# A change to a kernel

A Trainium2 kernel in raw Bass. Each change is traced through the code before it is run; then its result is given, and at the end why.

## The inputs

The reference program's inputs, by name, type and shape:

~~~text
dense_ctx: float32 [1024, 16]
ids: int32 [1024, 50]
tbl_0: float32 [1250, 300]
tbl_1: float32 [1250, 300]
tbl_2: float32 [1250, 300]
tbl_3: float32 [1000, 300]
tbl_4: float32 [1250, 300]
tbl_5: float32 [1250, 300]
tbl_6: float32 [1000, 300]
tbl_7: float32 [12500, 300]
tbl_8: float32 [1000, 300]
tbl_9: float32 [12500, 300]
tbl_10: float32 [1250, 300]
tbl_11: float32 [1000, 300]
tbl_12: float32 [1250, 300]
tbl_13: float32 [1000, 300]
tbl_14: float32 [1250, 300]
tbl_15: float32 [1250, 300]
tbl_16: float32 [1250, 300]
tbl_17: float32 [1000, 300]
tbl_18: float32 [12500, 300]
tbl_19: float32 [12500, 300]
tbl_20: float32 [1250, 300]
tbl_21: float32 [12500, 300]
tbl_22: float32 [1250, 300]
tbl_23: float32 [1250, 300]
tbl_24: float32 [1250, 300]
tbl_25: float32 [12500, 300]
tbl_26: float32 [1250, 300]
tbl_27: float32 [1000, 300]
tbl_28: float32 [1250, 300]
tbl_29: float32 [1250, 300]
tbl_30: float32 [1000, 300]
tbl_31: float32 [1250, 300]
tbl_32: float32 [1000, 300]
tbl_33: float32 [1000, 300]
tbl_34: float32 [1000, 300]
tbl_35: float32 [1000, 300]
tbl_36: float32 [1250, 300]
tbl_37: float32 [1250, 300]
tbl_38: float32 [1250, 300]
tbl_39: float32 [1000, 300]
tbl_40: float32 [1000, 300]
tbl_41: float32 [1000, 300]
tbl_42: float32 [1000, 300]
tbl_43: float32 [1000, 300]
tbl_44: float32 [1000, 300]
tbl_45: float32 [1000, 300]
tbl_46: float32 [1000, 300]
tbl_47: float32 [1000, 300]
tbl_48: float32 [1000, 300]
tbl_49: float32 [1000, 300]
r_label_embedding: float32 [1024, 200, 300]
W_top1: float32 [216, 512]
b_top1: float32 [512]
W_top2: float32 [512, 256]
b_top2: float32 [256]
W_top3: float32 [256, 1]
L0_rec_w1: float32 [300, 8]
L0_rec_b1: float32 [8]
L0_rec_w2: float32 [8, 1]
L0_rec_w3: float32 [300, 8]
L0_rec_b3: float32 [8]
L0_rec_w4: float32 [8, 1]
L0_rec_w5: float32 [600, 300]
L0_rec_b5: float32 [300]
L0_rec_w6: float32 [300, 300]
L0_rec_b6: float32 [300]
L0_rec_w7: float32 [44850, 300]
L0_rec_b7: float32 [300]
L0_rec_w8: float32 [600, 300]
L0_rec_b8: float32 [300]
L0_rec_v: float32 [300, 4]
~~~

## The kernel

This version passes the check below. Parts that the changes do not touch are left out, as marked.

~~~python
import concourse.bass as bass
import numpy as np
from concourse import mybir
BATCH, FEATS, EMB, KEYS = 1024, 50, 300, 200
DENSE, HID1, HID2, RANK, ATT = 16, 512, 256, 4, 8
VOCAB = [1250, 1250, 1250, 1000, 1250, 1250, 1000, 12500, 1000, 12500, 1250, 1000, 1250, 1000, 1250,
         1250, 1250, 1000, 12500, 12500, 1250, 12500, 1250, 1250, 1250, 12500, 1250, 1000, 1250, 1250,
# ... lines 8 to 21 stand in the diff
TILES_C = WIN + LEFT
KT = GROUPS * TILES_C
NPAIR = (KT + 1) // 2
H2W = EMB + 100
NEARBY = 8
ORDER = []
for n_ in range(WIN):
# ... lines 29 to 52 stand in the diff
    return 64 * t + 32 * s + e
def feature(c, s, t, e):
    return 150 * s + BLK * c + SUB * t + e
def split_index(n):
# ... lines 57 to 82 left out
    one = np.zeros((P, WIN), np.float32)
# ... lines 84 to 86 left out
    both = np.zeros((P, LEFT, 2, P), np.float32)
# ... lines 88 to 101 left out
SLOT = slots()
# ... lines 103 to 105 left out
    at = [SLOT[t] for t in active(s)]
# ... lines 107 to 123 left out
PAIR_BEGIN = [s for s in range(NSTEP) if s % KT % 2 == 0]
PAIR_END = [min(b + 1, b // KT * KT + KT - 1) for b in PAIR_BEGIN]
SPLIT_PAIRS = [q for q, b in enumerate(PAIR_BEGIN)
               if b >= FROM and len(active(b)) == len(active(PAIR_END[q])) == NS]
SPLIT_STEP = [False] * NSTEP
for q_ in SPLIT_PAIRS:
    SPLIT_STEP[PAIR_BEGIN[q_]:PAIR_END[q_] + 1] = [True] * (PAIR_END[q_] + 1 - PAIR_BEGIN[q_])
SPLIT_SUM = [sum(SPLIT_STEP[:s_ + 1]) for s_ in range(NSTEP)]
def is_split(s):
    return SPLIT_STEP[s]
def split_steps(s):
    return SPLIT_SUM[s]
# ... lines 136 to 144 stand in the diff
        while s in taken or tile_of(s + 1 + LA)[1] == "left":
            s += 1
        taken.add(s)
        at[key] = s
        return s
    split_at = {}
    for t in range(1, BT):
        n = 2 * t + 3
        s = BEGIN[n] - 1
        for u in range(TAIL):
            s = place(("tail", t, u), max(s + 1, BEGIN[n] + u * BESIDE[n] // 10))
            if u == H_UNITS - 1:
                h_at = s
# ... lines 158 to 164 stand in the diff
        assert s < JOIN[t] - LA, (t, s, JOIN[t])
    for u in range(TAIL - H_UNITS):
        place(("tail", 0, H_UNITS + u), 3 * u)
    dots, fin = {}, {}
    s, t, done, credit = 0, 0, 0, 0.0
    zend = {}
    while t < BT:
        if t not in fin and s >= END[t] + 1 and (t == 0 or s > zend[t - 1]):
            a = place(("fin", t, 0), s)
            fin[t] = a + 2
        if t in fin and s > fin[t]:
# ... lines 176 to 181 left out
            if done == KEYS:
# ... lines 183 to 186 left out
                t, done = t + 1, 0
# ... lines 188 to 203 left out
for s_, (t_, a_, b_) in DOTS.items():
    for k_ in range(a_, b_):
        if k_ % ZK == ZK - 1:
            CHUNK_AT[t_ * ZT + k_ // ZK] = s_
def beside(s):
    for n in range(2, 18):
        if BEGIN[n] <= s < BEGIN[n] + BESIDE[n]:
            return n, s - BEGIN[n], BESIDE[n]
# ... lines 212 to 219 stand in the diff
    ctx = ExitStack()
    with ctx:
        top = 16512
        def sb(name, shape, dt=f32, at=None):
            nonlocal top
            size = 4 * int(np.prod(shape[1:]))
            size = -(-size // 32) * 32
            if at is None:
                at = top
                top += size
            ends[name] = at + size
            return nc.alloc_sbuf_tensor_at(name, shape, dt, offset=at)
        ends = {}
        def sem(name):
            return ctx.enter_context(nc.semaphore(name))
        ids = sb("ids", [P, BT * 2 * XT], i32)
        offs = sb("offs", [P, XT], i32)
        idx = sb("idx", [P, 2, XT], i32)
        gate = sb("gate", [P, KT])
# ... lines 239 to 251 stand in the diff
        w7 = sb("w7", [P, WS, 2, EMB])
        full = sb("full", [P, NF, NS * P])
        bsel = sb("bsel", [P, 2, NS * P])
        bt1 = sb("bt1", [P, HID1 // P])
        bt2 = sb("bt2", [P, HID2 // P])
# ... lines 257 to 274 stand in the diff
        wv = sb("wv", [P, 2, XW])
        zc = sb("zc", [P, BT, KEYS + DENSE], at=small)
        wt1 = sb("wt1", [108, 2, HID1], at=ends["zc"])
        wt2 = sb("wt2", [P, HID1 // P, HID2], at=ends["wt1"])
        y1 = sb("y1", [P, HID1 // P, P], at=ends["wt2"])
        y2 = sb("y2", [P, HID2 // P, P], at=ends["y1"])
        zT = sb("zT", [108, 2, P], at=ends["y2"])
# ... lines 282 to 297 stand in the diff
        w1row = sb("w1row", [ATT, 2, XW], at=ends["w2rep"])
        assert ends["w1row"] <= ends["bsel"] and ends["stage"] <= ends["wins"]
        ps = ctx.enter_context(nc.psum_tensor("ps", [P, 8, 512], f32))
        att_in = sem("att_in")
# ... lines 302 to 304 left out
        x_in = [[sem(f"x_in{s}_{b}") for b in range(NXB)] for s in range(2)]
        w7_in = [sem(f"w7_in{g}") for g in range(WS)]
        le_in = [sem(f"le_in{g}") for g in range(ZR)]
# ... lines 308 to 310 left out
        init_done = sem("init_done")
# ... lines 312 to 314 left out
        g_step = sem("g_step")
# ... lines 316 to 318 left out
        att_step = sem("att_step")
        ew_done = sem("ew_done")
        pm_done = sem("pm_done")
        pooled = sem("pooled")
# ... lines 323 to 339 left out
        def cols(n, m):
            return slice(n * P, (n + m) * P)
        block = ctx.enter_context(nc.Block())
# ... lines 343 to 356 stand in the diff
            def load_w7(n):
                if n >= WS:
                    if n - WS in SPLIT_PAIRS:
                        r = SPLIT_PAIRS.index(n - WS)
                        if on_pool(r):
                            sp.wait_ge(low_w7_pool, low_counts(r)[0])
                        else:
                            sp.wait_ge(low_w7_dve, low_counts(r)[1])
                    else:
                        sp.wait_ge(summed, PAIR_END[n - WS] + 1)
                kp = PAIR_BEGIN[n] % KT // 2
                sp.dma_start(w7[:, n % WS, :, :].rearrange("p k u -> p (k u)"), t_w7[kp, :, :]
                             ).then_inc(w7_in[n % WS], 16)
            def load_le(c):
                if c >= ZR:
                    sp.wait_ge(zdone, c - ZR + 1)
                else:
                    sp.wait_ge(pooled, 2 * BT * NXB)
                t, a = divmod(c, ZT)
                sp.dma_start(le[:, c % ZR, :, :].rearrange("p k u -> p (k u)"),
                             t_le[t * P:(t + 1) * P, a * ZK * EMB:(a + 1) * ZK * EMB]).then_inc(le_in[c % ZR], 16)
# ... lines 378 to 380 left out
            for s in range(-LA - ahead, LOOPS):
# ... lines 382 to 384 left out
                if s == first_le:
                    sp.wait_ge(unit_ev, UNIT["tail", BT - 1, TAIL - 1] + 1)
                    sp.dma_start(wt1[:, :, :], t_wt1).then_inc(dense_in, 16)
                    sp.dma_start(wt2[:, :, :], t_wt2).then_inc(dense_in, 16)
                    sp.dma_start(zc[:, :, KEYS:], t_dense.rearrange("(t p) c -> p t c", p=P)).then_inc(dense_in, 16)
# ... lines 390 to 392 left out
                for t in range(BT):
                    if s == UNIT_AT["top", t, TOP - 1] + 1:
                        sp.wait_ge(unit_ev, UNIT["top", t, TOP - 1] + 1)
                        sp.dma_start(out[:, t * P:(t + 1) * P], yrow[:, t % 2, :]).then_inc(y_out[t % 2], 16)
            for t in range(BT):
                if UNIT_AT["top", t, TOP - 1] + 1 >= LOOPS:
                    sp.wait_ge(unit_ev, UNIT["top", t, TOP - 1] + 1)
                    sp.dma_start(out[:, t * P:(t + 1) * P], yrow[:, t % 2, :]).then_inc(y_out[t % 2], 16)
            for n in range(2):
                sp.wait_ge(y_out[n], BT // 2 * 16)
        @block.gpsimd
        def _(pool):
            nc.gpsimd.memset(ones[:, :], 1.0).then_inc(init_done, 1)
# ... lines 406 to 412 stand in the diff
                    pool.wait_ge(pooled, (n - 2) * NXB + 1)
                nc.gpsimd.tensor_tensor(idx[:, slot, :], ids[:, n * XT:(n + 1) * XT], offs[:, :],
                                        ALU.add).then_inc(idx_ready, 1)
                pool.wait_ge(idx_ready, n + 1)
# ... lines 417 to 423 stand in the diff
                        ).then_inc(x_in[slot][b], 16)
            def low_part(p):
                n = len(active(p)) * P
                pool.wait_ge(high, split_steps(p))
                if split_steps(p) > NH:
                    pool.wait_ge(summed, p - NH + 1)
                nc.gpsimd.tensor_tensor(crossL[:, p % NH, 0:n], full[:, p % NF, 0:n],
                                        crossH[:, p % NH, 0:n].bitcast(f32), ALU.subtract).then_inc(low, 1)
            def low_weights(r):
                m = SPLIT_PAIRS[r]
# ... lines 434 to 436 left out
            for s in range(-LA, NSTEP):
                if s + LA < NSTEP and is_split(s + LA):
                    low_part(s + LA)
                for r, m in enumerate(SPLIT_PAIRS):
                    if PAIR_BEGIN[m] - 2 == s and on_pool(r):
                        low_weights(r)
        @block.vector
        def _(dve):
            def scores(n, ts):
                slot = n % 2
# ... lines 447 to 454 stand in the diff
                        last = nc.vector.scalar_tensor_tensor(
                            junkv[:, 2 * ((t + slot) % 2) + head, :], x[:, slot, t, 0:EMB], 1.0,
# ... lines 457 to 496 stand in the diff
                sv = hs[:, :, :].rearrange("p c (t s e) -> p (c t) s e", t=2, s=2)
                nc.vector.tensor_tensor(sv[:, :, :, SUB:2 * SUB], hv, sv[:, :, :, 0:SUB],
                                        ALU.subtract).then_inc(hs_low, 1)
            def products(p):
                c, kind, m = tile_of(p)
                dve.wait_ge(spread_i, p + 1)
                if p >= NF:
                    if is_split(p - NF):
                        dve.wait_ge(low, split_steps(p - NF))
                    else:
                        dve.wait_ge(summed, p - NF + 1)
# ... lines 508 to 529 left out
            def key_scores(t, a, b):
                for k in range(a, b):
                    c = t * ZT + k // ZK
                    if k == 0:
                        dve.wait_ge(out8_mm, t + 1)
                        if t == 0:
                            dve.wait_ge(unit_ev, UNIT["tail", BT - 1, TAIL - 1] + 1)
                    if k % ZK == 0:
                        dve.wait_ge(le_in[c % ZR], (c // ZR + 1) * 16)
                    last = nc.vector.scalar_tensor_tensor(
                        le[:, c % ZR, k % ZK, :], le[:, c % ZR, k % ZK, :], 1.0, ps[:, OUT8, 0:EMB],
# ... lines 541 to 548 stand in the diff
            dve.wait_ge(g_step, 1)
# ... lines 550 to 563 stand in the diff
                if s + LA < NSTEP:
                    products(s + LA)
                for r, m in enumerate(SPLIT_PAIRS):
                    if PAIR_BEGIN[m] - 2 == s and not on_pool(r):
                        low_weights(r)
                if beside(s):
                    n, i, size = beside(s)
                    if n < 2 * BT:
                        if i < size - 2:
                            scores(n, share(XT, size - 2, i))
                        if i == size - 3:
# ... lines 575 to 583 stand in the diff
                if s in DOTS:
                    key_scores(*DOTS[s])
        @block.scalar
        def _(act):
# ... lines 588 to 597 stand in the diff
                                         accum_out=absum[:, t:t + 1]).then_inc(abs_done, 1)
            def exp_scores(n):
                act.wait_ge(score_step, (n + 1) * XT)
                if n > 0:
                    act.wait_ge(ew_done, n)
                for head in range(2):
                    last = nc.scalar.activation(es[:, head, :], score[:, head, :], ACT.Exp,
                                                bias=wv[:, head, EMB:XW])
                last.then_inc(es_done, 1)
# ... lines 607 to 617 stand in the diff
                                     ACT.Copy, scale=rsum[:, n % 2:n % 2 + 1]).then_inc(q_done, 1)
            def tail_unit(t, j):
                blocks = ps[0:CH, MISC, 0:3 * P].rearrange("p (c b) -> p c b", c=3)
# ... lines 621 to 630 stand in the diff
                    last = nc.scalar.activation(hT, blocks, ACT.Copy)
                elif j == 4:
                    last = nc.scalar.activation(f6[:, :], rows, ACT.Copy)
                elif j == 5:
                    last = nc.scalar.activation(featT, blocks, ACT.Copy)
                else:
                    last = nc.scalar.activation(out8[:, t, :], rows, ACT.Copy)
                last.then_inc(unit_ev, 1)
            def high_half(t):
# ... lines 640 to 646 stand in the diff
            def join_unit(t, j):
                act.wait_ge(unit_mm, UNIT["join", t, j] + 1)
                if j == 0 and BEFORE[t] is not None:
                    act.wait_ge(spread_i, END[BEFORE[t]])
                    act.wait_ge(product, END[BEFORE[t]])
                slot = SLOT[t]
                blocks = ps[:, MISC, :].rearrange("p (c b) -> p c b", b=P)
                if j == 0:
                    last = nc.scalar.activation(hT2[:, slot, 0:4, :], blocks, ACT.Copy)
# ... lines 656 to 663 left out
            def fin_unit(t):
# ... lines 665 to 667 left out
                nc.scalar.activation(featT, ps[0:CH, MISC, 0:3 * P].rearrange("p (c b) -> p c b", c=3),
                                     ACT.Copy).then_inc(unit_ev, 1)
            def top_unit(t, j):
                act.wait_ge(unit_mm, UNIT["top", t, j] + 1)
# ... lines 672 to 678 left out
                else:
                    dst, b_, n = ((y1, bt1, HID1 // P), (y2, bt2, HID2 // P))[j - 1]
                    for c in range(n):
                        last = nc.scalar.activation(dst[:, c, :], ps[:, MISC, c * P:(c + 1) * P], ACT.Relu,
                                                    bias=b_[:, c:c + 1])
# ... lines 684 to 693 left out
            def left_rows(p):
# ... lines 695 to 699 left out
                nc.scalar.activation(bsel[:, m % 2, 0:n], ps[:, MISC, 0:n], ACT.Copy).then_inc(unit_ev, 1)
            def high_part(p):
                n = len(active(p)) * P
                act.wait_ge(product, p + 1)
                if split_steps(p) > NH:
                    act.wait_ge(summed, p - NH + 1)
                elif split_steps(p) == 1:
                    act.wait_ge(pooled, 2 * BT * NXB)
                nc.scalar.activation(crossH[:, p % NH, 0:n], full[:, p % NF, 0:n], ACT.Copy).then_inc(high, 1)
            def high_weights(r):
                m = SPLIT_PAIRS[r]
                act.wait_ge(w7_in[m % WS], (m // WS + 1) * 16)
                if r >= HS:
                    act.wait_ge(summed, PAIR_END[SPLIT_PAIRS[r - HS]] + 1)
                elif r == 0:
                    act.wait_ge(pooled, 2 * BT * NXB)
                nc.scalar.activation(w7H[:, r % HS, :, :], w7[:, m % WS, :, :], ACT.Copy).then_inc(high_w7, 1)
            def f7_rows(t):
                act.wait_ge(summed, END[t])
                nc.scalar.activation(h2[:, t, 0:EMB], ps[:, ACC + SLOT[t], 0:EMB], ACT.Copy).then_inc(f7_out, 1)
            act.wait_ge(stage_in, 16)
            nc.scalar.activation(pick[:, :], stage[:, :], ACT.Copy).then_inc(picked, 1)
            act.wait_ge(wv_mm, 1)
            nc.scalar.activation(wv[:, :, :], ps[:, 0:2, 0:XW], ACT.Copy).then_inc(wv_ready, 1)
# ... lines 724 to 740 left out
            act.wait_ge(g_step, 2)
            for s in range(-LA, LOOPS):
# ... lines 743 to 751 left out
                if beside(s):
                    n, i, size = beside(s)
# ... lines 754 to 759 left out
                    if i == size - 1 and 2 < n <= 2 * BT:
                        normalise(n - 1)
                for t in range(1, BT):
# ... lines 763 to 765 left out
                    unit(*key)
                for t in range(BT):
                    if END[t] == s:
# ... lines 769 to 790 stand in the diff
            def transposes(src):
                for c in range(3):
# ... lines 793 to 816 stand in the diff
            def join_unit(t, j):
                ready(UNIT["join", t, j])
                if j == 0:
                    pe.wait_ge(hs_low, t + 1)
                for n in range(4):
                    b = 4 * j + n
                    if b < 3 * GROUPS:
                        if b < GROUPS:
                            src = hs[:, b, :]
                        else:
                            w = (BLK * (b - GROUPS) + BLK) % EMB
                            src = h2[:, t, w:w + P]
                        last = nc.tensor.transpose(ps[:, MISC, n * P:(n + 1) * P], src, ident[:, :])
                last.then_inc(unit_mm, 1)
            def fin_unit(t):
                ready(UNIT["fin", t, 0])
                pe.wait_ge(f7_out, t + 1)
                transposes(h2[:, t, 0:EMB]).then_inc(unit_mm, 1)
            def finish_out8(t):
                pe.wait_ge(unit_ev, UNIT["fin", t, 0] + 1)
                if t > 0:
# ... lines 838 to 844 stand in the diff
                ready(UNIT["top", t, j])
                if j == 0:
                    pe.wait_ge(zdone, (t + 1) * ZT)
                    pe.wait_ge(dense_in, 48)
                    for c in range(2):
                        last = nc.tensor.transpose(ps[0:108, MISC, c * P:(c + 1) * P],
                                                   zc[:, t, c * 108:(c + 1) * 108], ident[:, :])
                elif j == TOP - 1:
                    for k in range(HID2 // P):
                        last = nc.tensor.matmul(ps[0:1, MISC, 0:P], wt3[:, k:k + 1], y2[:, k, :],
# ... lines 855 to 871 left out
            def features(p):
# ... lines 873 to 876 left out
                if kind == "left":
                    ready(UNIT["left", p, 0])
                    lhs = pick[:, WIN + (2 * m + 1) * P:WIN + (2 * m + 2) * P]
# ... lines 880 to 883 left out
                    lhs = pick[:, WIN + 2 * m * P:WIN + (2 * m + 1) * P]
                else:
                    col = pick[:, m:m + 1]
                    lhs = bass.AP(col.tensor, col.offset, [col.ap[0], [0, P]])
                if p >= 2:
                    pe.wait_ge(product, p - 1)
                for n, at, w in runs(p):
                    last = nc.tensor.matmul(ps[:, ABANK + p % 2, cols(n, w)].rearrange("p (t b) -> p t b", b=P),
                                            lhs, hT2[:, at, c, :], start=True, stop=True)
                last.then_inc(spread_i, 1)
            def add(s):
                tiles = active(s)
                for t in tiles:
                    if JOIN[t] == s:
                        if BEFORE[t] is not None:
# ... lines 899 to 905 stand in the diff
                    r = SPLIT_PAIRS.index(m)
                    if s == PAIR_BEGIN[m]:
                        if on_pool(r):
# ... lines 909 to 918 left out
                    for n, t in enumerate(tiles):
                        last = nc.tensor.matmul(ps[:, ACC + SLOT[t], 0:EMB], crossL[:, s % NH, cols(n, 1)], wh,
                                                start=False, stop=(s == END[t] - 1))
                else:
                    if s == PAIR_BEGIN[m]:
                        pe.wait_ge(w7_in[m % WS], (m // WS + 1) * 16)
                    pe.wait_ge(product, s + 1)
                    for n, t in enumerate(tiles):
                        last = nc.tensor.matmul(ps[:, ACC + SLOT[t], 0:EMB], full[:, s % NF, cols(n, 1)],
# ... lines 928 to 936 stand in the diff
            for j in range(JOINS):
                join_unit(0, j)
            pe.wait_ge(picked, 1)
            for s in range(-LA, LOOPS):
                if s + LA < NSTEP:
                    features(s + LA)
                if 0 <= s < NSTEP:
                    add(s)
                for key in UNITS_OF.get(s, ()):
                    unit(*key)
                if s in FIN_AT.values():
                    finish_out8(min(t for t in FIN_AT if FIN_AT[t] == s))
# ... lines 949 to 955 stand in the diff
    a = {k: np.asarray(v) for k, v in inputs.items()}
    i, j, ok = pair_indices()
    lo, hi = np.minimum(i, j), np.maximum(i, j)
    row = lo * EMB - lo * (lo + 1) // 2 + (hi - lo - 1)
    assert len(np.unique(row[ok])) == ok.sum() == EMB * (EMB - 1) // 2
    w7 = a["L0_rec_w7"][np.where(ok, row, 0)]
    w7[~ok] = 0
    w7 = w7.reshape(NPAIR, 2, P, EMB).transpose(0, 2, 1, 3).reshape(NPAIR, P, 2 * EMB)
    v = a["L0_rec_v"]
    def rows(index):
        r = v[index]
# ... lines 967 to 988 stand in the diff
        "bt2": a["b_top2"].reshape(HID2 // P, P).T,
# ... lines 990 to 996 stand in the diff
    named, args = {}, []
    for name, arr in arrays.items():
        arr = np.ascontiguousarray(arr)
        named[f"in_{name}"] = arr
        args.append(nc.dram_tensor(f"in_{name}", arr.shape, mybir.dt.from_np(arr.dtype), kind="ExternalInput").ap())
    args.append(nc.dram_tensor("out_y", (1, BATCH), mybir.dt.float32, kind="ExternalOutput").ap())
    build(nc, *args)
    r = _run(nc, [named], core_ids=[0])
    return r.results[0]["out_y"].reshape(BATCH, 1)
~~~

## The check

Each version is built for the chip and then run in the instruction-level simulator with its race detector on. The run must end, and the outputs must be finite and agree with the reference within bounds. A version can fail by a data race, a semaphore race, a deadlock, NaN or inf, wrong values, a read of memory that it has not written, or a refusal by the build. The simulator fills memory that was never written with NaN and refuses most reads of bytes that still belong to an earlier tile.

## Change 1, to the kernel above

~~~diff
--- before.py
+++ after.py
@@ -8,14 +8,17 @@
          1000, 1250, 1000, 1000, 1000, 1000, 1250, 1250, 1250, 1000] + [1000] * 10
 ROWS = sum(VOCAB)
 PAD = float(np.float32(-2 ** 32 + 1))
+LEAST = float(np.finfo(np.float32).min)
 P = 128
 BT = BATCH // P
 CH = EMB // 3
 HALF = P // 2
 XT = FEATS // 2
-XB = 5
-NXB = XT // XB
 XW = EMB + 1
+PARTS, PSAM = 4, 16
+ROUNDS = 6
+BLOCK = [0, 5, 9, 13, 17, 21, 25]
+NXB = len(BLOCK) - 1
 GROUPS, BLK, SUB = 5, 30, 15
 WIN = 2 * BLK
 LEFT = 11
@@ -29,24 +32,24 @@
     ORDER.append(("window", n_))
     if n_ % 5 == 4 and n_ // 5 < LEFT:
         ORDER.append(("left", n_ // 5))
-JOIN = [0, 82, 181, 216, 378, 445, 545, 579]
+JOIN = [0, 124, 200, 290, 364, 488, 564, 654]
 END = [j + KT for j in JOIN]
 NSTEP = max(END)
-FROM = 200
-LA = 4
-NF, NH = 6, 5
+FROM = 286
+LA = 6
+NF, NH = 6, 7
 NS = 4
 WS, HS = 4, 3
-GAP = 8
+GAP = 9
 ZK = 5
 ZT = KEYS // ZK
-ZR = 6
+ZR = 5
 Z_RATE = {4: 2.8, 3: 2.8, 2: 1.9, 1: 0.9, 0: 5.0}
 TAIL, TOP, JOINS = 7, 4, 4
 H_UNITS = 3
-ATT_STEPS = 6
+ATT_STEPS = 16
 ROWS_FIRST = 22
-BESIDE = {**{n_: 20 for n_ in range(2, 6)}, **{n_: 11 for n_ in range(6, 16)}, 16: 8, 17: 8}
+BESIDE = {2: 34, 3: 34, 4: 34, 5: 28, **{n_: 18 for n_ in range(6, 10)}, **{n_: 12 for n_ in range(10, 16)}, 16: 8, 17: 8}
 BEGIN = {n_: sum(BESIDE[a] for a in range(2, n_)) for n_ in range(2, 19)}
 ACC, POOLED, ABANK, OUT8, MISC = 0, 3, 4, 6, 7
 def row_of(s, t, e):
@@ -136,9 +139,10 @@
 def pair_at(s):
     return PAIR_BEGIN.index(s if s in PAIR_BEGIN else s - 1)
 def on_pool(r):
-    return r >= 0
+    return PAIR_BEGIN[SPLIT_PAIRS[r]] > END[0] and r % 4 != 3
 def low_counts(r):
-    return r + 1, 0
+    n = sum(on_pool(a) for a in range(r + 1))
+    return n, r + 1 - n
 def plan():
     taken, at = set(), {}
     def place(key, s):
@@ -158,7 +162,7 @@
         split_at[t] = h_at + 1
     for t in range(1, BT):
         prev = BEFORE[t]
-        s = max(split_at[t], END[prev] - LA if prev is not None else JOIN[t] - LA - 8)
+        s = max(split_at[t], END[prev] - LA if prev is not None else JOIN[t] - LA - 16)
         split_at[t] = s
         for u in range(JOINS):
             s = place(("join", t, u), s + 1)
@@ -212,8 +216,10 @@
     return None
 def share(total, parts, n):
     return range(total * n // parts, total * (n + 1) // parts)
+def block_of(t):
+    return max(t - 1, 0) // PARTS
 def build(nc, t_table, t_ids, t_offs, t_le, t_w7, t_vi, t_vj, t_att, t_w5, t_w6, t_w8, t_bias,
-          t_wt1, t_bt1, t_wt2, t_bt2, t_wt3, t_dense, t_ident, t_sel, t_pick, out):
+          t_wt1, t_bt1, t_wt2, t_bt2, t_wt3, t_dense, t_ident, t_sel, t_mask, t_pick, out):
     f32, f32r, i32 = mybir.dt.float32, mybir.dt.float32r, mybir.dt.int32
     ALU, ACT, AX = mybir.AluOpType, mybir.ActivationFunctionType, mybir.AxisListType
     from contextlib import ExitStack
@@ -239,13 +245,13 @@
         ident = sb("ident", [P, P])
         ones = sb("ones", [1, P])
         pick = sb("pick", [P, WIN + LEFT * 2 * P], f32r)
-        bias = sb("bias", [1, 4, EMB])
+        bias = sb("bias", [1, EMB])
         h2 = sb("h2", [P, BT, H2W])
         out8 = sb("out8", [P, BT, EMB])
-        w8 = sb("w8", [CH, 6, EMB])
-        qT = sb("qT", [CH, 3, 2, P])
-        hT = qT[:, :, 0, :]
-        featT = qT[:, :, 1, :]
+        w8 = sb("w8", [CH + 1, 6, EMB])
+        qT = sb("qT", [CH + 1, 3, 2, P])
+        hT = qT[0:CH, :, 0, :]
+        featT = qT[0:CH, :, 1, :]
         hs = sb("hs", [P, GROUPS, P])
         hT2 = sb("hT2", [P, NS, GROUPS, P], f32r)
         wins = sb("wins", [P, NS, 2 * GROUPS, P])
@@ -257,18 +263,20 @@
         wt3 = sb("wt3", [P, HID2 // P])
         big = top
         x = sb("x", [P, 2, XT, XW])
-        pm = sb("pm", [P, XT * 2 * HALF])
+        pm = sb("pm", [P, P + ROUNDS * PARTS * 2 * PSAM])
+        top += 10240
         crossH = sb("crossH", [P, NH, NS * P], f32r, at=big)
         crossL = sb("crossL", [P, NH, NS * P], f32r, at=ends["crossH"])
         w7H = sb("w7H", [P, HS, 2, EMB], f32r, at=ends["crossL"])
         w7L = sb("w7L", [P, HS, 2, EMB], f32r, at=ends["w7H"])
         le = sb("le", [P, ZR, ZK, EMB], at=ends["w7L"])
-        assert ends["le"] <= ends["pm"]
-        vi = pm[:, 0:KT * RANK]
-        vj = pm[:, KT * RANK:2 * KT * RANK]
+        assert ends["le"] <= top
+        spare = h2[:, :, :].rearrange("p t e -> p (t e)")
+        vi = spare[:, 0:KT * RANK]
+        vj = spare[:, KT * RANK:2 * KT * RANK]
         small = top
-        w5 = sb("w5", [CH, 6, EMB])
-        w6 = sb("w6", [CH, 3, EMB])
+        w5 = sb("w5", [CH + 1, 6, EMB])
+        w6 = sb("w6", [CH + 1, 3, EMB])
         junkv = sb("junkv", [P, 4, EMB])
         q = sb("q", [P, 2, EMB])
         f6 = sb("f6", [P, EMB])
@@ -282,16 +290,21 @@
         yrow = sb("yrow", [1, 2, P], at=ends["zT"])
         assert ends["yrow"] <= ends["wv"]
         junka = sb("junka", [P, EMB])
-        sel = sb("sel", [P, HALF])
+        sel = sb("sel", [P, HALF + PSAM])
+        mask = sb("mask", [P, 2, PARTS], i32)
         score = sb("score", [P, 2, XT])
         absum = sb("absum", [P, XT])
         iszero = sb("iszero", [P, XT], i32)
         padrow = sb("padrow", [P, XT])
         es = sb("es", [P, 2, XT])
         ew = sb("ew", [P, 2, XT])
-        mx = sb("mx", [P, 2])
-        mxo = sb("mxo", [P, 2])
-        negmax = sb("negmax", [P, 2])
+        mx = sb("mx", [P, 2, PARTS])
+        mxo = sb("mxo", [P, 2, PARTS])
+        lone = sb("lone", [P, 2])
+        lone_at = sb("lone_at", [P, 2, PARTS])
+        negmax = sb("negmax", [P, 2, PARTS])
+        neg_at = sb("neg_at", [P, 2, PARTS])
+        neg_lone = sb("neg_lone", [P, 2])
         rsum = sb("rsum", [P, 2])
         stage = sb("stage", [P, WIN + LEFT * 2 * P], at=ends["hT2"])
         w2rep = sb("w2rep", [ATT, 2, P], at=ends["full"])
@@ -343,14 +356,14 @@
         @block.sync
         def _(sp):
             for dst, src in ((ids[:, :], t_ids), (offs[:, :], t_offs), (w2rep[:, :, :], t_att[:, :, 0:P]),
-                             (w1row[:, :, :], t_att[:, :, P:P + XW]), (sel[:, :], t_sel),
-                             (ident[:, :], t_ident), (bias[:, :, :], t_bias)):
+                             (w1row[:, :, :], t_att[:, :, P:P + XW]), (sel[:, :], t_sel), (mask[:, :, :], t_mask),
+                             (ident[:, :], t_ident), (bias[:, :], t_bias)):
                 sp.dma_start(dst, src).then_inc(att_in, 16)
             sp.dma_start(stage[:, :], t_pick).then_inc(stage_in, 16)
-            sp.wait_ge(x_in[0][0], 16 * XB)
+            sp.wait_ge(x_in[0][0], 16 * BLOCK[1])
             sp.dma_start(vi, t_vi).then_inc(v_in, 16)
             sp.dma_start(vj, t_vj).then_inc(v_in, 16)
-            sp.wait_ge(x_in[0][NXB - 1], 16 * XB)
+            sp.wait_ge(x_in[0][NXB - 1], 16 * PARTS)
             for dst, src in ((w5[:, :, :], t_w5), (w6[:, :, :], t_w6), (w8[:, :, :], t_w8),
                              (bt1[:, :], t_bt1), (bt2[:, :], t_bt2), (wt3[:, :], t_wt3)):
                 sp.dma_start(dst, src).then_inc(const_in, 16)
@@ -406,7 +419,9 @@
             nc.gpsimd.memset(padrow[:, :], PAD).then_inc(init_done, 1)
             nc.gpsimd.memset(x[:, :, :, EMB:XW], 1.0).then_inc(init_done, 1)
             nc.gpsimd.memset(hs[:, :, :], 0.0).then_inc(init_done, 1)
-            pool.wait_ge(att_in, 7 * 16)
+            nc.gpsimd.memset(lone_at[:, :, :], LEAST).then_inc(init_done, 1)
+            nc.gpsimd.memset(neg_at[:, :, :], LEAST).then_inc(init_done, 1)
+            pool.wait_ge(att_in, 8 * 16)
             for n in range(2 * BT):
                 slot = n % 2
                 if n >= 2:
@@ -417,7 +432,7 @@
                 for b in range(NXB):
                     if n >= 2 and b:
                         pool.wait_ge(pooled, (n - 2) * NXB + b + 1)
-                    for t in range(XB * b, XB * (b + 1)):
+                    for t in range(BLOCK[b], BLOCK[b + 1]):
                         nc.gpsimd.indirect_dma_start(
                             out=x[:, slot, t, 0:EMB], out_offset=None, in_=t_table,
                             in_offset=bass.IndirectOffsetOnAxis(ap=idx[:, slot, t:t + 1], axis=0),
@@ -447,8 +462,9 @@
                 for t in ts:
                     if t == 0 and n > 0:
                         dve.wait_ge(es_done, n)
-                    if t % XB == 0:
-                        dve.wait_ge(x_in[slot][t // XB], (n // 2 + 1) * (16 * XB))
+                    if t in BLOCK:
+                        m = BLOCK.index(t)
+                        dve.wait_ge(x_in[slot][m], (n // 2 + 1) * 16 * (BLOCK[m + 1] - BLOCK[m]))
                     if n > 0 or t > 1:
                         dve.wait_ge(score_step, n * XT + (t - 1))
                     for head in range(2):
@@ -457,40 +473,77 @@
                             wv[:, head, 0:EMB], ALU.mult, ALU.mult, accum_out=score[:, head, t:t + 1])
                     last.then_inc(score_step, 1)
             def maxima(n):
+                done = n * ATT_STEPS
+                rest = es[:, :, 1:XT].rearrange("p h (f j) -> p h j f", j=PARTS)
                 dve.wait_ge(abs_done, (n + 1) * XT)
                 nc.vector.tensor_scalar(iszero[:, :], absum[:, :], 0.0, None, ALU.is_equal).then_inc(att_step, 1)
-                dve.wait_ge(att_step, n * ATT_STEPS + 1)
+                dve.wait_ge(att_step, done + 1)
                 dve.wait_ge(es_done, n + 1)
                 nc.vector.nop(nofuse=True)
                 for head in range(2):
                     last = nc.vector.copy_predicated(es[:, head, :], iszero[:, :], padrow[:, :])
                 last.then_inc(att_step, 1)
-                dve.wait_ge(att_step, n * ATT_STEPS + 2)
-                nc.vector.reduce_max(mx[:, :], es[:, :, :], AX.X).then_inc(att_step, 1)
-                dve.wait_ge(att_step, n * ATT_STEPS + 3)
-                nc.vector.tensor_copy(mxo[0:HALF, :], mx[HALF:P, :])
-                nc.vector.tensor_copy(mxo[HALF:P, :], mx[0:HALF, :]).then_inc(att_step, 1)
-                dve.wait_ge(att_step, n * ATT_STEPS + 4)
-                nc.vector.tensor_tensor(mxo[:, :], mx[:, :], mxo[:, :], ALU.max).then_inc(att_step, 1)
-                dve.wait_ge(att_step, n * ATT_STEPS + 5)
-                nc.vector.tensor_scalar(negmax[:, :], mxo[:, :], -1.0, None, ALU.mult).then_inc(att_step, 1)
+                dve.wait_ge(att_step, done + 2)
+                nc.vector.reduce_max(mx[:, :, :], rest, AX.X)
+                nc.vector.tensor_copy(lone[0:HALF, :], es[HALF:P, :, 0])
+                nc.vector.tensor_copy(lone[HALF:P, :], es[0:HALF, :, 0]).then_inc(att_step, 1)
+                dve.wait_ge(att_step, done + 3)
+                nc.vector.tensor_tensor(lone[:, :], lone[:, :], es[:, :, 0], ALU.max).then_inc(att_step, 1)
+                dve.wait_ge(att_step, done + 4)
+                lv = lone[:, :]
+                lv = bass.AP(lv.tensor, lv.offset, [lv.ap[0], [1, 2], [0, PARTS]])
+                nc.vector.copy_predicated(lone_at[:, :, :], mask[:, :, :], lv).then_inc(att_step, 1)
+                dve.wait_ge(att_step, done + 5)
+                nc.vector.tensor_tensor(mx[:, :, :], mx[:, :, :], lone_at[:, :, :], ALU.max).then_inc(att_step, 1)
+                dve.wait_ge(att_step, done + 6)
+                nc.vector.tensor_copy(mxo[0:HALF, :, :], mx[HALF:P, :, :])
+                nc.vector.tensor_copy(mxo[HALF:P, :, :], mx[0:HALF, :, :]).then_inc(att_step, 1)
+                dve.wait_ge(att_step, done + 7)
+                nc.vector.tensor_tensor(mx[:, :, :], mx[:, :, :], mxo[:, :, :], ALU.max).then_inc(att_step, 1)
+                dve.wait_ge(att_step, done + 8)
+                for a in range(4):
+                    b = a ^ 1
+                    last = nc.vector.tensor_copy(mxo[32 * a:32 * (a + 1), :, :], mx[32 * b:32 * (b + 1), :, :])
+                last.then_inc(att_step, 1)
+                dve.wait_ge(att_step, done + 9)
+                nc.vector.tensor_tensor(mx[:, :, :], mx[:, :, :], mxo[:, :, :], ALU.max).then_inc(att_step, 1)
+                dve.wait_ge(att_step, done + 10)
+                nc.vector.stream_shuffle(mxo[:, :, :], mx[:, :, :], [a ^ PSAM for a in range(32)]
+                                         ).then_inc(att_step, 1)
+                dve.wait_ge(att_step, done + 11)
+                nc.vector.tensor_tensor(mx[:, :, :], mx[:, :, :], mxo[:, :, :], ALU.max).then_inc(att_step, 1)
+                dve.wait_ge(att_step, done + 12)
+                nc.vector.tensor_scalar(negmax[:, :, :], mx[:, :, :], -1.0, None, ALU.mult).then_inc(att_step, 1)
+                dve.wait_ge(att_step, done + 13)
+                nc.vector.copy_predicated(neg_at[:, :, :], mask[:, :, :], negmax[:, :, :]).then_inc(att_step, 1)
+                dve.wait_ge(att_step, done + 14)
+                nc.vector.reduce_max(neg_lone[:, :], neg_at[:, :, :], AX.X).then_inc(att_step, 1)
+                dve.wait_ge(att_step, done + 15)
+                nv = negmax[:, :, :]
+                nv = bass.AP(nv.tensor, nv.offset, [nv.ap[0], [PARTS, 2], [1, PARTS], [0, ROUNDS]])
+                nc.vector.tensor_tensor(rest, rest, nv, ALU.add)
+                nc.vector.tensor_tensor(es[:, :, 0], es[:, :, 0], neg_lone[:, :], ALU.add).then_inc(att_step, 1)
             def reciprocal(n):
                 dve.wait_ge(pooled, (n + 1) * NXB)
                 nc.vector.reciprocal(rsum[:, n % 2:n % 2 + 1], ps[:, POOLED, EMB:XW]).then_inc(rsum_done, 1)
-            def spread(n, part):
-                lo, hi = ((0, 7), (7, 13), (13, 19), (19, XT))[part]
-                if part == 0:
-                    dve.wait_ge(ew_done, n + 1)
-                    if n > 0:
-                        dve.wait_ge(pooled, n * NXB)
-                    else:
-                        dve.wait_ge(g_step, 2)
-                pv = pm[:, :].rearrange("p (t h b) -> p t h b", t=XT, h=2)[:, lo:hi, :, :]
-                e = ew[:, :, lo:hi]
-                ev = bass.AP(e.tensor, e.offset, [e.ap[0], [1, hi - lo], [XT, 2], [0, HALF]])
-                sv = sel[:, :]
-                sv = bass.AP(sv.tensor, sv.offset, [sv.ap[0], [0, hi - lo], [0, 2], [1, HALF]])
-                nc.vector.tensor_tensor(pv, ev, sv, ALU.mult).then_inc(pm_done, 1)
+            def spread(n):
+                dve.wait_ge(ew_done, n + 1)
+                if n > 0:
+                    dve.wait_ge(pooled, n * NXB)
+                e = ew[:, :, 0:1]
+                v = sel[:, 0:HALF]
+                nc.vector.tensor_tensor(
+                    pm[:, 0:P].rearrange("p (j h b) -> p j h b", j=PARTS, h=2),
+                    bass.AP(e.tensor, e.offset, [e.ap[0], [0, PARTS], [XT, 2], [0, PSAM]]),
+                    bass.AP(v.tensor, v.offset, [v.ap[0], [PSAM, PARTS], [0, 2], [1, PSAM]]),
+                    ALU.mult).then_inc(pm_done, 1)
+                e = ew[:, :, 1:2]
+                v = sel[:, HALF:HALF + PSAM]
+                nc.vector.tensor_tensor(
+                    pm[:, P:].rearrange("p (t h b) -> p t h b", h=2, b=PSAM),
+                    bass.AP(e.tensor, e.offset, [e.ap[0], [1, XT - 1], [XT, 2], [0, PSAM]]),
+                    bass.AP(v.tensor, v.offset, [v.ap[0], [0, XT - 1], [0, 2], [1, PSAM]]),
+                    ALU.mult).then_inc(pm_done, 1)
             def low_half(t):
                 dve.wait_ge(hs_high, t + 1)
                 hv = h2[:, t, 0:EMB].rearrange("p (s a e) -> p a s e", s=2, e=SUB)
@@ -541,8 +594,9 @@
                         ALU.mult, ALU.mult, accum_out=zc[:, t, k:k + 1])
                     if k % ZK == ZK - 1:
                         last.then_inc(zdone, 1)
+            nc.vector.memset(qT[96:CH + 1, 0, :, :], 1.0).then_inc(init_done, 1)
             dve.wait_ge(wv_ready, 1)
-            dve.wait_ge(init_done, 4)
+            dve.wait_ge(init_done, 7)
             scores(0, range(ROWS_FIRST))
             dve.wait_ge(v_in, 32)
             nc.vector.tensor_tensor(vi, vi, vj, ALU.mult).then_inc(g_step, 1)
@@ -550,14 +604,12 @@
             nc.vector.reduce_sum(gate[:, :], vi.rearrange("p (t c) -> p t c", c=RANK), AX.X).then_inc(g_step, 1)
             scores(0, range(ROWS_FIRST, XT))
             maxima(0)
-            for part in range(4):
-                spread(0, part)
+            spread(0)
             scores(1, range(ROWS_FIRST))
             reciprocal(0)
             scores(1, range(ROWS_FIRST, XT))
             maxima(1)
-            for part in range(4):
-                spread(1, part)
+            spread(1)
             reciprocal(1)
             low_half(0)
             for s in range(-LA, LOOPS):
@@ -575,9 +627,8 @@
                             maxima(n)
                     if i == size - 1 and 2 < n <= 2 * BT:
                         reciprocal(n - 1)
-                    if n < 2 * BT and i >= size - 2:
-                        for part in share(4, 2, i - size + 2):
-                            spread(n, part)
+                    if n < 2 * BT and i == size - 1:
+                        spread(n)
                 for t in range(1, BT):
                     if HSPLIT_AT[t] == s:
                         low_half(t)
@@ -588,10 +639,11 @@
             def absolutes(n, ts):
                 slot = n % 2
                 for t in ts:
-                    if t % XB == 0:
-                        act.wait_ge(x_in[slot][t // XB], (n // 2 + 1) * (16 * XB))
+                    if t in BLOCK:
+                        m = BLOCK.index(t)
+                        act.wait_ge(x_in[slot][m], (n // 2 + 1) * 16 * (BLOCK[m + 1] - BLOCK[m]))
                     if t == 0 and n > 0:
-                        act.wait_ge(att_step, n * ATT_STEPS - (ATT_STEPS - 1))
+                        act.wait_ge(att_step, (n - 1) * ATT_STEPS + 1)
                     if n > 0 or t > 0:
                         act.wait_ge(abs_done, n * XT + t)
                     nc.scalar.activation(junka[:, :], x[:, slot, t, 0:EMB], ACT.Abs,
@@ -607,11 +659,8 @@
             def exp_weights(n):
                 act.wait_ge(att_step, (n + 1) * ATT_STEPS)
                 if n > 0:
-                    act.wait_ge(pm_done, n * 4)
-                for head in range(2):
-                    last = nc.scalar.activation(ew[:, head, :], es[:, head, :], ACT.Exp,
-                                                bias=negmax[:, head:head + 1])
-                last.then_inc(ew_done, 1)
+                    act.wait_ge(pm_done, n * 2)
+                nc.scalar.activation(ew[:, :, :], es[:, :, :], ACT.Exp).then_inc(ew_done, 1)
             def normalise(n):
                 act.wait_ge(rsum_done, n + 1)
                 nc.scalar.activation(q[:, n % 2, :], ps[:, POOLED, 0:EMB],
@@ -621,10 +670,16 @@
                 rows = ps[:, MISC, 0:EMB]
                 act.wait_ge(unit_mm, UNIT["tail", t, j] + 1)
                 if j < 2:
-                    last = nc.scalar.activation(
-                        qT[:, :, :, j * HALF:(j + 1) * HALF],
-                        ps[0:CH, MISC, 0:3 * P].rearrange("p (c h b) -> p c h b", c=3, h=2), ACT.Copy)
+                    if j == 0:
+                        act.wait_ge(init_done, 7)
+                    for head in range(2):
+                        last = nc.scalar.activation(
+                            qT[0:CH, :, head, j * HALF:(j + 1) * HALF].rearrange("p c (j b) -> p c j b", b=PSAM),
+                            ps[0:CH, MISC, 0:3 * P].rearrange("p (c j h b) -> p h c j b", c=3, h=2, b=PSAM)[:, head],
+                            ACT.Copy)
                 elif j == 2:
+                    if t == 0:
+                        act.wait_ge(g_step, 2)
                     nc.scalar.activation(h2[:, t, 0:EMB], rows, ACT.Copy)
                     last = nc.scalar.activation(h2[:, t, EMB:H2W], ps[:, MISC, 0:H2W - EMB], ACT.Copy)
                 elif j == 3:
@@ -640,7 +695,7 @@
                 act.wait_ge(unit_ev, UNIT["tail", t, H_UNITS - 1] + 1)
                 if t > 0:
                     act.wait_ge(unit_ev, UNIT["join", t - 1, JOINS - 1] + 1)
-                act.wait_ge(init_done, 4)
+                act.wait_ge(init_done, 7)
                 hv = h2[:, t, 0:EMB].rearrange("p (s a e) -> p a s e", s=2, e=SUB)
                 sv = hs[:, :, :].rearrange("p c (t s e) -> p (c t) s e", t=2, s=2)
                 nc.scalar.activation(sv[:, :, :, 0:SUB].bitcast(f32r), hv, ACT.Copy).then_inc(hs_high, 1)
@@ -769,22 +824,25 @@
                         f7_rows(t)
         @block.tensor
         def _(pe):
-            pe.wait_ge(att_in, 7 * 16)
+            pe.wait_ge(att_in, 8 * 16)
             for head in range(2):
                 last = nc.tensor.matmul(ps[:, head, 0:XW], w2rep[:, head, :], w1row[:, head, :],
                                         start=True, stop=True)
             last.then_inc(wv_mm, 1)
-            def pool_rows(n, ts):
-                pmv = pm[:, :].rearrange("p (t m) -> p t m", t=XT)
-                for t in ts:
-                    if t == 0:
-                        pe.wait_ge(pm_done, n * 4 + 4)
+            def pool_rows(n, rounds):
+                parts = pm[:, P:].rearrange("p (t m) -> p t m", m=2 * PSAM)
+                for f in rounds:
+                    if f == 0:
+                        pe.wait_ge(pm_done, n * 2 + 2)
                         if n > 0:
                             pe.wait_ge(q_done, n)
-                    last = nc.tensor.matmul(ps[:, POOLED, 0:XW], pmv[:, t, :], x[:, n % 2, t, :],
-                                            start=(t == 0), stop=(t == XT - 1))
-                    if t % XB == XB - 1:
-                        last.then_inc(pooled, 1)
+                        nc.tensor.matmul(ps[:, POOLED, 0:XW], pm[:, 0:P], x[:, n % 2, 0, :], start=True, stop=False)
+                    for j in range(PARTS):
+                        t = PARTS * f + j
+                        last = nc.tensor.matmul(ps[32 * j:32 * (j + 1), POOLED, 0:XW], parts[:, t, :],
+                                                x[:, n % 2, 1 + t, :], start=False, stop=(f == ROUNDS - 1),
+                                                tile_position=(0, 32 * j))
+                    last.then_inc(pooled, 1)
             def ready(u):
                 if u > 0:
                     pe.wait_ge(unit_ev, u)
@@ -793,24 +851,25 @@
                     last = nc.tensor.transpose(ps[0:CH, MISC, c * P:(c + 1) * P],
                                                src[:, c * CH:(c + 1) * CH], ident[:, :])
                 return last
-            def small_products(bank, b_, terms):
-                nc.tensor.matmul(ps[:, bank, 0:EMB], ones[:, :], bias[:, b_, :], start=True, stop=False)
+            def small_products(terms):
                 for a, (lhs, rhs) in enumerate(terms):
-                    last = nc.tensor.matmul(ps[:, bank, 0:EMB], lhs, rhs, start=False, stop=(a == len(terms) - 1))
+                    last = nc.tensor.matmul(ps[:, MISC, 0:EMB], lhs, rhs, start=(a == 0), stop=(a == len(terms) - 1))
                 return last
             def tail_unit(t, j):
                 ready(UNIT["tail", t, j])
+                rows = [CH + 1, CH, CH]
                 if j == 0:
                     pe.wait_ge(q_done, t * 2 + 2)
                 if j < 2:
                     last = transposes(q[:, j, :])
                 elif j == 2:
-                    last = small_products(MISC, 0, [(qT[:, c, head, :], w5[:, 3 * head + c, :])
-                                                    for head in range(2) for c in range(3)])
+                    last = small_products([(qT[0:rows[c] - head * (c == 0), c, head, :],
+                                            w5[0:rows[c] - head * (c == 0), 3 * head + c, :])
+                                           for head in range(2) for c in range(3)])
                 elif j == 4:
-                    last = small_products(MISC, 1, [(hT[:, c, :], w6[:, c, :]) for c in range(3)])
+                    last = small_products([(qT[0:rows[c], c, 0, :], w6[0:rows[c], c, :]) for c in range(3)])
                 elif j == 6:
-                    last = small_products(MISC, 3, [(featT[:, c, :], w8[:, c, :]) for c in range(3)])
+                    last = small_products([(qT[0:rows[c], c, 1, :], w8[0:rows[c], c, :]) for c in range(3)])
                 else:
                     last = transposes(h2[:, t, 0:EMB] if j == 3 else f6[:, :])
                 last.then_inc(unit_mm, 1)
@@ -838,7 +897,7 @@
                     pe.wait_ge(zdone, t * ZT)
                 nc.tensor.matmul(ps[:, OUT8, 0:EMB], ident[:, :], out8[:, t, :], start=True, stop=False)
                 for c in range(3):
-                    last = nc.tensor.matmul(ps[:, OUT8, 0:EMB], featT[:, c, :], w8[:, 3 + c, :], start=False,
+                    last = nc.tensor.matmul(ps[:, OUT8, 0:EMB], featT[:, c, :], w8[0:CH, 3 + c, :], start=False,
                                             stop=(c == 2))
                 last.then_inc(out8_mm, 1)
             def top_unit(t, j):
@@ -899,7 +958,7 @@
                             pe.wait_ge(f7_out, BEFORE[t] + 1)
                         if ACC + SLOT[t] == POOLED:
                             pe.wait_ge(q_done, 2 * BT)
-                        nc.tensor.matmul(ps[:, ACC + SLOT[t], 0:EMB], ones[:, :], bias[:, 2, :],
+                        nc.tensor.matmul(ps[:, ACC + SLOT[t], 0:EMB], ones[:, :], bias[:, :],
                                          start=True, stop=False)
                 m, k = pair_at(s), s % KT % 2
                 if is_split(s):
@@ -928,9 +987,9 @@
                                                 w7[:, m % WS, k, :], start=False, stop=(s == END[t] - 1))
                 last.then_inc(summed, 1)
             pe.wait_ge(wv_ready, 1)
-            pe.wait_ge(init_done, 4)
-            pool_rows(0, range(XT))
-            pool_rows(1, range(XT))
+            pe.wait_ge(init_done, 7)
+            pool_rows(0, range(ROUNDS))
+            pool_rows(1, range(ROUNDS))
             pe.wait_ge(const_in, 6 * 16)
             for j in range(H_UNITS):
                 tail_unit(0, j)
@@ -949,7 +1008,7 @@
                 if beside(s):
                     n, i, size = beside(s)
                     if 1 <= i < size - 1 and 2 < n <= 2 * BT:
-                        pool_rows(n - 1, share(XT, size - 2, i - 1))
+                        pool_rows(n - 1, share(ROUNDS, size - 2, i - 1))
 def kernel(**inputs):
     import concourse.bacc as _bacc
     from concourse.bass_utils import run_bass_kernel_spmd as _run
@@ -967,22 +1026,32 @@
         r[~ok] = 0
         return r[:KT].transpose(1, 0, 2).reshape(P, KT * RANK)
     first = np.cumsum([0] + VOCAB[:-1])
-    offs = first.reshape(XT, 2).T.repeat(HALF, axis=0)
-    ids = a["ids"].reshape(2 * BT, HALF, XT, 2).transpose(3, 1, 0, 2).reshape(P, 2 * BT * XT)
+    p = np.arange(P)
+    feat, sample = np.zeros((P, XT), np.int64), np.zeros((P, XT), np.int64)
+    feat[:, 0], sample[:, 0] = FEATS - 2 + p // HALF, p % HALF
+    for t in range(XT - 1):
+        feat[:, 1 + t], sample[:, 1 + t] = t // PARTS * 8 + p // PSAM, t % PARTS * PSAM + p % PSAM
+    offs = first[feat]
+    ids = np.concatenate([a["ids"][HALF * n + sample, feat] for n in range(2 * BT)], axis=1)
     att = np.zeros((ATT, 2, P + XW), np.float32)
     for n, (wa, ba, wb) in enumerate((("w1", "b1", "w2"), ("w3", "b3", "w4"))):
         att[:, n, 0:P] = a["L0_rec_" + wb].reshape(ATT, 1)
         att[:, n, P:P + EMB] = a["L0_rec_" + wa].T
         att[:, n, P + EMB] = a["L0_rec_" + ba]
+    def chunks(w, b):
+        m = a["L0_rec_" + w].reshape(-1, CH, EMB).transpose(1, 0, 2)
+        more = np.zeros((1,) + m.shape[1:], np.float32)
+        more[0, 0] = a["L0_rec_" + b]
+        return np.concatenate([m, more], axis=0)
     arrays = {
         "table": np.concatenate([a[f"tbl_{n}"] for n in range(FEATS)], axis=0),
         "ids": ids, "offs": offs.astype(np.int32),
         "le": a["r_label_embedding"].reshape(BATCH, KEYS * EMB),
         "w7": w7, "vi": rows(i), "vj": rows(j), "att": att,
-        "w5": a["L0_rec_w5"].reshape(6, CH, EMB).transpose(1, 0, 2),
-        "w6": a["L0_rec_w6"].reshape(3, CH, EMB).transpose(1, 0, 2),
-        "w8": a["L0_rec_w8"].reshape(6, CH, EMB).transpose(1, 0, 2),
-        "bias": np.stack([a["L0_rec_b5"], a["L0_rec_b6"], a["L0_rec_b7"], a["L0_rec_b8"]])[None],
+        "w5": chunks("w5", "b5"),
+        "w6": chunks("w6", "b6"),
+        "w8": chunks("w8", "b8"),
+        "bias": a["L0_rec_b7"][None],
         "wt1": a["W_top1"].reshape(2, 108, HID1).transpose(1, 0, 2),
         "bt1": a["b_top1"].reshape(HID1 // P, P).T,
         "wt2": a["W_top2"].reshape(HID1 // P, P, HID2).transpose(1, 0, 2),
@@ -990,7 +1059,9 @@
         "wt3": a["W_top3"].reshape(HID2 // P, P).T,
         "dense": a["dense_ctx"],
         "ident": np.eye(P, dtype=np.float32),
-        "sel": np.tile(np.eye(HALF, dtype=np.float32), (2, 1)),
+        "sel": np.concatenate([np.tile(np.eye(HALF, dtype=np.float32), (2, 1)),
+                               np.tile(np.eye(PSAM, dtype=np.float32), (8, 1))], axis=1),
+        "mask": (p[:, None, None] // PSAM % PARTS == np.arange(PARTS)).repeat(2, axis=1).astype(np.int32),
         "pick": selectors(),
     }
     nc = _bacc.Bacc("TRN2", target_bir_lowering=False, num_devices=1)
~~~

### Trace

**1. The diff, hunk by hunk.**
- Constants: `LEAST`, `PARTS, PSAM = 4, 16`, `ROUNDS = 6`, `BLOCK`, `NXB` 6. New `JOIN`, `FROM` 286, `LA` 6, `NH` 7, `ZR` 5, `ATT_STEPS` 16, `BESIDE`.
- `on_pool`/`low_counts`: split weights now shared by Pool and DVE.
- `plan`: 16 steps of slack.
- Allocation: `bias` shrinks; `w5`, `w6`, `w8`, `qT` get partition 100; `pm` shrinks; `vi`/`vj` move into `h2`; new `mask`, `lone`, `lone_at`, `neg_at`, `neg_lone`.
- SP and Pool: 8 attention loads, block waits, two memsets.
- DVE: `maxima`, `spread`, `qT` memset. ACT: `exp_weights`, the `qT` copies, a `g_step` wait.
- PE: `pool_rows` with column tiles in bank 3, biases through row 100.
- Host: ids, offs, weights, sel, mask.

**2. Gather blocks and `pooled`.** `BLOCK` is 0,5,9,13,17,21,25. Round f reads x columns 1+4f to 4+4f, plus column 0 at f=0. Round 0 reads 0..4, round 1 reads 5..8, round 5 reads 21..24, so block b equals round b. Pool overwrites block b after `pooled >= (n-2)*NXB + b + 1`, which is round b of n-2 finished. `x_in` waits are 80 for block 0 and 64 for the rest, times n//2+1. SP's `16 * BLOCK[1]` = 80 and `16 * PARTS` = 64 agree. `pooled` ends at 16*6 = 96, and every alias wait uses `2 * BT * NXB`.

**3. Does `maxima` count to 16?** Increments: iszero 1, predicated copy 2, lone copies 3, lone max 4, lone_at 5, mx max 6, half swap 7, max 8, quadrant swap 9, max 10, shuffle 11, max 12, negmax 13, neg_at 14, reduce 15, final add 16. Each consumer waits for the count of its producer. Where several instructions share an increment (3, 7, 9, 16), they write disjoint bytes and the increment is on the last; the PSUM page of the Trainium skill calls the VectorE queue strict FIFO. The next call's first wait, (n+1)*16+1, follows every use of `negmax` and `mx`.

**4. Is the maximum over the right set?** Column 1+t at partition p holds sample 16*(t%4)+p%16 and feature (t//4)*8+p//16. `rest` as p h j f reduces over f to mx[p,h,j]. Swaps by 64, 32 and 16 cover the eight values of p//16. `lone` joins features 48 and 49 of sample p%64, and mask j = p//16%4 puts it in the matching column, the rest being `LEAST`. `neg_at` picks the same column back. Only masked positions are rewritten, so the memset values survive; DVE waits `init_done` 7.

**5. Is `init_done` 7?** Pool: ones, padrow, x, hs, lone_at, neg_at = 6; DVE's `qT` memset = 1. Total 7, and all waits ask for the total. `att_in`: eight loads, 128. DVE reads `mask` and `sel` after `wv_ready`, which follows PE's wait for 128 through `wv_mm`.

**6. `spread` and pooling.** `pm[:, 0:P]` columns are j*32+h*16+b with weight ew[p,h,0]*sel[p,16j+b]. The others are P+t*32+h*16+b, with the 16-wide identity; 128+24*32 = 896, the allocated width. Each operand has three free dimensions. Two increments per call meet `n * 2 + 2` on PE and `n * 2` on ACT. Overwriting `pm` waits `pooled >= n*6`.

**7. Could the bank-3 accumulation lose data?** The first matmul has start=True over 128 partitions and columns 0:301. Later ones, start=False, go to partitions 32j..32j+31 of the same columns, whose bits are set. Each output's start partition equals its column tile 32j. The PSUM page allows different column tiles in one bank at once; all use row tile 0. Adding is therefore right.

**8. Row order downstream.** Transposed columns are (j h b); the ACT copy selects head and stores 64 samples at j*64. Both sides are [100,3,4,16], matching `c j b`.

**9. Row 100 of `qT`.** DVE writes 96..100 of chunk 0, both heads. ACT's overwrite of 0..99 waits `init_done` 7, so 96..99 are ordered. Row 100 stays 1. `w5`: head 0 chunk 0 uses 101 rows, head 1 chunk 0 uses 100, so b5 is added once. `w6` and `w8` add theirs once; `finish_out8` uses `w8[0:CH]`. `chunks` fills that row with the bias at chunk 0 and zero elsewhere.

**10. `vi`/`vj` in `h2`.** KT = 5*71 = 355; 2*355*4 = 2840 floats of 3200. The first ACT write of `h2` (tail 0, j == 2) now waits `g_step` 2, after the reduce that reads `vi`. Later writers are ACT instructions behind it.

**11. Overlay space.** crossH 14336 + crossL 14336 + w7H 7200 + w7L 7200 + le 30016 = 73088. x 60224 + pm 3584 + 10240 = 74048. The assert holds. Elsewhere `bias` gives back 3600 bytes against about 1 KiB more here and a few hundred in small tensors, so the total falls.

**12. LA equals NF: deadlock?** DVE step s does products(s+6), waiting `summed >= s+1`, which is PE add(s). PE step s first does features(s+6), needing product s+5, made in DVE step s-2; add(s) needs product s+1. No cycle. In split steps DVE waits for low_part(s), which needs `summed >= s-6`. With NH 7, low_part(q) waits add(q-7), the same slot. The order of ACT's calls inside a step is left out.

**13. First split step.** Four tiles are active from 290, so the first split is 290; its high part comes near step 284. BEGIN[16] = 274, and pooling ends at step 280. `pooled` 96 is met beforehand, and `q_done` 16 near 281 precedes slot use at 290.

**14. Low weights on DVE.** Pairs 290..354 go to DVE, later ones three of four to Pool. `low_counts` counts both; `load_w7` waits on the matching semaphore. The bodies of `low_weights` on DVE and PE's wait values are left out.

**15. Schedule.** JOIN minus END of predecessor is 364-355, 488-479, 564-555, 654-645: 9 each, equal to `GAP`. Joins start at END-5, leaving room before JOIN-6 for four units around left tiles. Tile 1: tail begins at 101, split near 109, joins near 110–114, below 118. The first left tile, p=5, now falls in step -1; the unit numbering for it is left out.

**16. Empty rounds.** share(6, 32, ..) is often empty; `last.then_inc` is inside the loop, so nothing stale is incremented.

**17. Weighing.** No printed line gives a fault. The riskiest new access is `vi`/`vj` lying in `h2`, closed by `act.wait_ge(g_step, 2)`; next is the column-tiled accumulation, closed by the full-width start=True matmul. What remains is the left-out numbering, the order of ACT's calls and the DVE low-weight path. The forecast is a pass.

Verdict before the run: it passes the check (chance of passing: 77 in 100).

### Result

The version passed the check. It also gave the right result on a Trainium2 chip.

## Why change 1 passed

A near version failed with a data race:

~~~text
RaceCondition: Serialization hazard (Pool instruction with Q7 core 6 writing SBUF partitions 96-111 then Pool instruction with Q7 core 0 writing SBUF partitions 96-111): the earlier instruction is Pool instruction #8 and engine Pool is only synchronized with Pool instructions through #4 when the current instruction issues; two Q7 cores both reading, or both writing, the same 16 SBUF partitions at the same time can corrupt data and hang the Pool engine (seen on trn2 hardware). Make the Pool engine wait for the earlier instruction's completion before it issues the current one.
Earlier instruction:
[cut]
~~~

From that version to this one:

~~~diff
--- before.py
+++ after.py
@@ -420,5 +420,4 @@
             nc.gpsimd.memset(x[:, :, :, EMB:XW], 1.0).then_inc(init_done, 1)
             nc.gpsimd.memset(hs[:, :, :], 0.0).then_inc(init_done, 1)
-            nc.gpsimd.memset(qT[96:CH + 1, 0, :, :], 1.0).then_inc(init_done, 1)
             nc.gpsimd.memset(lone_at[:, :, :], LEAST).then_inc(init_done, 1)
             nc.gpsimd.memset(neg_at[:, :, :], LEAST).then_inc(init_done, 1)
@@ -596,4 +595,5 @@
                     if k % ZK == ZK - 1:
                         last.then_inc(zdone, 1)
+            nc.vector.memset(qT[96:CH + 1, 0, :, :], 1.0).then_inc(init_done, 1)
             dve.wait_ge(wv_ready, 1)
             dve.wait_ge(init_done, 7)
~~~

The place most easily broken is the ones row, partition 100 of `qT`, which the bias rows of `w5`, `w6` and `w8` multiply. The memset reaching it here starts at partition 96, and this version issues it on VectorE: `nc.vector.memset(qT[96:CH + 1, 0, :, :], 1.0).then_inc(init_done, 1)`.

The near version had the same line as `nc.gpsimd.memset`, between the memsets of `hs` and `lone_at`, and failed. The rule is the message's: two Q7 cores writing the same 16 partitions need a wait between their Pool instructions. Cores are counted from the operand's start, so core 0 of the `qT` memset writes partitions 96-111, which core 6 writes in a memset starting at 0. The bytes differ; the partitions do not. The message names no tensors; the pair is likely the memset of `hs`, then that of `qT`.

Here every printed Pool compute operand starts at partition 0, so each core keeps its own partitions; the body of `low_weights` is not printed. The count stays seven, six from Pool and one from DVE, and ACT's `act.wait_ge(init_done, 7)` orders its overwrite of `qT` partitions 96-99 after the memset. The message says the hazard was seen on trn2; no chip run of the near version is shown.

The trace in hindsight. The forecast was right. Step 9 came nearest: it closed order and row contents but never asked which engine may start at partition 96; step 5 counted Pool's six memsets without their core map.

False: step 3, "The next call's first wait" is on `abs_done`; (n+1)*16+1 is its first `att_step` wait. Its list of shared increments also leaves out 2, which the two `copy_predicated` calls on `es` share; they too write disjoint bytes. Step 11, "`bias` gives back 3600 bytes": allocations round to 32, so 4800-1216 = 3584; the total still falls. Step 15, "tail begins at 101": `place` gets max(102, 102), so 102 at the earliest.

Steps 12, 14 and 15 left ACT's call order, `low_weights` with PE's waits, and left-tile numbering open on unprinted lines; the pass settles these for the simulator, and the chip's right result agrees.

To carry over. When a Pool compute instruction is added whose operand starts at a partition other than 0, count its Q7 cores from that start and compare them with the neighbouring Pool instructions: without a wait between, two cores must not write the same 16 partitions, even at different bytes.
